# Two-layer macaron block: gated FFN, non-local and causal attention, low-rank experts

A Trainium2 kernel in Tile, and a series of changes to it. Each change is traced through the code, then its result is given.

The residual `x` stays in SBUF for 4096 tokens, cut into ten groups of one or two batches; each group passes an FFN and non-local attention, then an FFN, experts, causal attention and experts again. Every part is a generator that yields cost estimates, and a host loop interleaves one `main` FFN with side lines, so the code order of the instructions is fixed while the kernel is built. TensorE writes PSUM: `quad` takes four banks (scores in columns 0:384 of each bank, `po` in 384:512), the `pf` tiles three and `pm` one. ScalarE runs the activations, VectorE evacuates, reduces and adds residuals, and GpSimd does SBUF-only work. Semaphores derived from tile accesses order the engines, and the `left` counters limit how many lines hold a resource.

## The inputs

The reference program's inputs, by name, type and shape:

~~~text
L0_attn_x: float32 [16, 256, 128]
L0_attn_W_theta: float32 [32, 128]
L0_attn_W_phi: float32 [32, 128]
L0_attn_W_g: float32 [128, 128]
L0_ffn_w1_w: float32 [512, 128]
L0_ffn_w1_s: float32 [512]
L0_ffn_w2_w: float32 [512, 128]
L0_ffn_w2_s: float32 [512]
L0_ffn_h1_w: float32 [512, 512]
L0_ffn_h1_s: float32 [512]
L0_ffn_h2_w: float32 [512, 512]
L0_ffn_h2_s: float32 [512]
L0_ffn_w3_w: float32 [128, 512]
L0_ffn_w3_s: float32 [128]
L1_attn_W_Q: float32 [128, 128]
L1_attn_W_K: float32 [128, 128]
L1_attn_W_V: float32 [128, 128]
L1_attn_W_O: float32 [128, 128]
L1_ffn_Wr: float32 [8, 128]
L1_ffn_A: float32 [8, 64, 128]
L1_ffn_Bw: float32 [8, 128, 64]
~~~

## The kernel

This version passes the check below.

~~~python
import math
from collections import Counter
from contextlib import ExitStack
import numpy as np
import concourse.bass as bass
import concourse.tile as tile
from concourse import mybir
from concourse.masks import make_causal_mask, make_identity
from concourse._compat import with_exitstack
F32 = mybir.dt.float32
U32 = mybir.dt.uint32
AF = mybir.ActivationFunctionType
ALU = mybir.AluOpType
AX = mybir.AxisListType
PSUM = bass.MemoryType.PSUM
P = 128
B, S, D = 16, 256, 128
NT = B * S // P
GT = 4
TG = GT * P
PATIENCE = 3.0
BATCHES = [2] * 6 + [1] * 4
FIRST = [sum(BATCHES[:g]) for g in range(len(BATCHES))]
NG = len(BATCHES)
HID = 512
KC = HID // P
LAT = 32
NH, DK = 16, 8
NE, RANK = 8, 64
EPS = 1e-5
NEG = -1e30
@with_exitstack
def macaron_kernel(ctx: ExitStack, tc: tile.TileContext, a: dict, out: bass.AP):
    nc = tc.nc
    cst = ctx.enter_context(tc.tile_pool(name="cst", bufs=1))
    lnp = ctx.enter_context(tc.tile_pool(name="lnp", bufs=2))
    act = ctx.enter_context(tc.tile_pool(name="act", bufs=2))
    att = ctx.enter_context(tc.tile_pool(name="att", bufs=2))
    prb = ctx.enter_context(tc.tile_pool(name="prb", bufs=3))
    sml = ctx.enter_context(tc.tile_pool(name="sml", bufs=3))
    ps_s = ctx.enter_context(tc.tile_pool(name="ps_s", bufs=1, space=PSUM))
    ps_f = ctx.enter_context(tc.tile_pool(name="ps_f", bufs=3, space=PSUM))
    ps_m = ctx.enter_context(tc.tile_pool(name="ps_m", bufs=1, space=PSUM))
    quad = ps_s.tile([P, 4, TG], F32, name="quad")
    sc, po = quad[:, :, : 3 * P], quad[:, :, 3 * P :]
    x = cst.tile([P, NT, D], F32, name="x")
    xd = a["x"].rearrange("(n p) d -> p n d", p=P)
    def load_x(g):
        ts = slice(2 * FIRST[g], 2 * (FIRST[g] + BATCHES[g]))
        nc.sync.dma_start(x[:, ts, :], xd[:, ts, :])
    def load(name, shape, src, queue):
        t = cst.tile(shape, F32, name=name)
        queue.dma_start(t, src)
        return t
    load_x(0)
    w1T = load("w1T", [P, HID], a["w1T"], nc.scalar)
    w2T = load("w2T", [P, HID], a["w2T"], nc.scalar)
    s1 = load("s1", [P, KC], a["s1"], nc.gpsimd)
    s2 = load("s2", [P, KC], a["s2"], nc.gpsimd)
    g1s = load("g1s", [P, KC], a["g1s"], nc.gpsimd)
    g2s = load("g2s", [P, KC], a["g2s"], nc.gpsimd)
    h1T = load("h1T", [P, KC, HID], a["h1T"].rearrange("(k p) o -> p k o", p=P), nc.sync)
    load_x(1)
    h2T = load("h2T", [P, KC, HID], a["h2T"].rearrange("(k p) o -> p k o", p=P), nc.sync)
    w3s = load("w3s", [P, KC, D], a["w3T"].rearrange("(k p) o -> p k o", p=P), nc.sync)
    s3 = load("s3", [P, D], a["s3"].partition_broadcast(P), nc.sync)
    wth = load("wth", [LAT, D], a["wth"], nc.sync)
    wph = load("wph", [LAT, D], a["wph"], nc.sync)
    wgT = load("wgT", [P, D], a["wgT"], nc.sync)
    wrT = load("wrT", [P, NE], a["wrT"], nc.sync)
    ea = load("ea", [P, KC, D], a["ea"].rearrange("(c p) h -> p c h", p=P), nc.sync)
    ebT = load("ebT", [P, KC, D], a["ebT"].rearrange("(c p) h -> p c h", p=P), nc.sync)
    eid = load("eid", [P, KC], a["eid"], nc.sync)
    for g in range(2, NG):
        load_x(g)
    wqk = load("wqk", [P, 2, D], a["wqk"].rearrange("d (n k) -> d n k", n=2), nc.sync)
    wvT = load("wvT", [P, D], a["wvT"], nc.sync)
    wo = load("wo", [P, 2, D], a["wo"].rearrange("(h p) d -> p h d", p=P), nc.sync)
    cosT = load("cosT", [P, S], a["cosT"], nc.sync)
    sinT = load("sinT", [P, S], a["sinT"], nc.sync)
    qmask = load("qmask", [P, 2], a["qmask"], nc.sync)
    kmask = load("kmask", [P, 4], a["kmask"], nc.sync)
    kone = load("kone", [P, 4], a["kone"], nc.sync)
    mrow = load("mrow", [P, 2], a["mrow"], nc.sync)
    ident = cst.tile([P, P], F32, name="ident")
    make_identity(nc, ident)
    hident = cst.tile([P, P], F32, name="hident")
    nc.gpsimd.tensor_scalar(hident, ident, 0.5, None, ALU.mult)
    causal = cst.tile([P, P], F32, name="causal")
    make_causal_mask(nc, causal, NEG)
    vms, mxs = [], []
    for i in range(2):
        vm = cst.tile([P, GT, 4, 4, 32], F32, name=f"vm{i}")
        nc.gpsimd.memset(vm, 0.0)
        for j in range(4):
            o = 8 + 16 * (j % 2)
            nc.gpsimd.memset(vm.rearrange("p t r j c -> p (t r) j c")[:, :, j, o : o + DK], 1.0)
        vms.append(vm)
        mx = cst.tile([P, 2, P], F32, name=f"mx{i}")
        nc.gpsimd.memset(mx, 0.0)
        mxs.append(mx)
    mhalf = cst.tile([P, GT], F32, name="mhalf")
    nc.gpsimd.memset(mhalf, -0.5)
    pht = cst.tile([P, D], F32, name="pht")
    def fold_w3():
        for k in range(KC):
            nc.vector.scalar_tensor_tensor(w3s[:, k, :], w3s[:, k, :], 0.5, s3, ALU.mult, ALU.mult)
    def fold_rest():
        nc.gpsimd.tensor_scalar(ebT, ebT, 0.5, None, ALU.mult)
        pn = ps_m.tile([P, D], F32, name="pm")
        nc.tensor.matmul(pn, wph, wth, start=True, stop=True)
        nc.vector.tensor_scalar(pht, pn, 1.0 / math.sqrt(D), None, ALU.mult)
    def step(*chain, bank=None, until=None, take=(), free=(), after=None, exps=False):
        return dict(chain=chain, bank=bank, until=until, take=take, free=free, after=after, exps=exps, done=0.0)
    def normed(g):
        n, t0 = 2 * BATCHES[g], 2 * FIRST[g]
        yield step(("DVE", 0.44 * n), ("POOL", 1.3), ("DVE", 0.4 * n), take=("xn",))
        st = sml.tile([P, GT, 6], F32, name="st")
        mv = sml.tile([P, GT, 2], F32, name="mv")
        for t in range(n):
            nc.vector.bn_stats(st[:, t, :], x[:, t0 + t, :])
        for t in range(n):
            nc.vector.bn_aggr(mv[:, t, :], st[:, t, :])
        ve = sml.tile([P, GT], F32, name="ve")
        nc.gpsimd.tensor_scalar(ve[:, :n], mv[:, :n, 1], EPS, None, ALU.add)
        rstd = sml.tile([P, GT], F32, name="rstd")
        nc.gpsimd.tensor_tensor(rstd[:, :n], ve[:, :n], mhalf[:, :n], ALU.pow)
        xn = lnp.tile([P, GT, D], F32, name="xn", bufs=3)
        for t in range(n):
            nc.vector.tensor_scalar(
                xn[:, t, :], x[:, t0 + t, :], mv[:, t, 0:1], rstd[:, t : t + 1], ALU.subtract, ALU.mult
            )
        return xn
    def by_feature(g, xn, keep=False):
        n = 2 * BATCHES[g]
        yield step(
            ("PE", 0.15 * n), ("DVE", 0.17 * n), bank="m", until="DVE", take=("xnT",), free=() if keep else ("xn",)
        )
        pt = ps_m.tile([P, GT, P], F32, name="pm")
        for t in range(n):
            nc.tensor.transpose(pt[:, t, :], xn[:, t, :], ident)
        xnT = lnp.tile([P, TG], F32, name="xnT", bufs=6)
        nc.vector.tensor_copy(xnT[:, : n * P], pt[:, :n, :].rearrange("p t n -> p (t n)"))
        return xnT
    def add_residual(g, po):
        xs = x[:, 2 * FIRST[g] : 2 * (FIRST[g] + BATCHES[g]), :]
        nc.vector.tensor_tensor(xs, xs, po, ALU.add)
    xnTs = {}
    def ahead(g):
        xn = yield from normed(g)
        xnTs[g] = yield from by_feature(g, xn)
    def ffn(g):
        n = 2 * BATCHES[g]
        N = n * P
        yield step(("PE", 0.43 * n), ("ACT", 0.7), ("DVE", 0.8))
        xnT = xnTs.pop(g)
        h = act.tile([P, KC, TG], F32, name="h")
        for c in range(KC):
            if c > 0:
                yield step(
                    ("PE", 0.43 * n), ("ACT", 0.7), ("DVE", 0.8),
                    free=("xnT",) if c == KC - 1 else (),
                )
            pu = ps_f.tile([P, TG], F32, name="pf")
            pw = pu[:, N:] if 2 * N <= TG else ps_f.tile([P, TG], F32, name="pf")
            nc.tensor.matmul(pu[:, :N], w1T[:, c * P : (c + 1) * P], xnT[:, :N], start=True, stop=True)
            nc.tensor.matmul(pw[:, :N], w2T[:, c * P : (c + 1) * P], xnT[:, :N], start=True, stop=True)
            sil = act.tile([P, TG], F32, name="sil")
            nc.scalar.activation(sil[:, :N], pu[:, :N], AF.Silu, scale=s1[:, c : c + 1])
            nc.vector.scalar_tensor_tensor(
                h[:, c, :N], pw[:, :N], s2[:, c : c + 1], sil[:, :N], ALU.mult, ALU.mult
            )
        for w, s in ((h1T, g1s), (h2T, g2s)):
            nh = act.tile([P, KC, TG], F32, name="h")
            for c in range(KC):
                yield step(("PE", 0.43 * n))
                ph = ps_f.tile([P, TG], F32, name="pf")
                for k in range(KC):
                    if k == KC // 2:
                        yield step(("PE", 0.43 * n), ("ACT", 0.7))
                    nc.tensor.matmul(
                        ph[:, :N], w[:, k, c * P : (c + 1) * P], h[:, k, :N],
                        start=(k == 0), stop=(k == KC - 1),
                    )
                nc.scalar.activation(nh[:, c, :N], ph[:, :N], AF.Gelu, scale=s[:, c : c + 1])
            h = nh
        for t in range(n):
            yield step(("PE", 1.8), *([("DVE", 0.7)] if t == n - 1 else []), exps=True)
            if t == 0:
                po = ps_f.tile([P, TG], F32, name="pf")
            for k in range(KC):
                nc.tensor.matmul(
                    po[:, t * P : (t + 1) * P], h[:, k, t * P : (t + 1) * P], w3s[:, k, :],
                    start=(k == 0), stop=(k == KC - 1),
                )
        add_residual(g, po[:, :N].rearrange("p (t d) -> p t d", d=D))
    def nonlocal_attn(g):
        nb = BATCHES[g]
        xn = yield from normed(g)
        xnT = yield from by_feature(g, xn, keep=True)
        def product(lhs, rhs, name):
            pp = ps_m.tile([P, 2, D], F32, name="pm")
            for b in range(nb):
                if lhs is None:
                    for t in range(2):
                        v = xn[:, 2 * b + t, :]
                        nc.tensor.matmul(pp[:, b, :], v, v, start=(t == 0), stop=(t == 1))
                else:
                    nc.tensor.matmul(pp[:, b, :], lhs[:, b, :], rhs, start=True, stop=True)
            m = act.tile([P, 2, D], F32, name=name)
            nc.vector.tensor_copy(m[:, :nb], pp[:, :nb])
            return m
        yield step(("PE", 0.45 * nb), ("DVE", 0.2 * nb), bank="m", until="DVE", free=("xn",))
        gram = product(None, None, "gram")
        yield step(("PE", 0.22 * nb), ("DVE", 0.2 * nb), bank="m", until="DVE")
        m = product(gram, pht, "gph")
        yield step(("PE", 0.22 * nb), ("DVE", 0.2 * nb), bank="m", until="DVE")
        m = product(m, wgT, "eff")
        yield step(("PE", 0.45 * nb), ("DVE", 0.35 * nb), bank="m", until="DVE", free=("xnT",))
        po = ps_m.tile([P, GT, D], F32, name="pm")
        for t in range(2 * nb):
            nc.tensor.matmul(po[:, t, :], xnT[:, t * P : (t + 1) * P], m[:, t // 2, :], start=True, stop=True)
        add_residual(g, po[:, : 2 * nb, :])
    def first_tokens(nb, xnT):
        cls = act.tile([P, 2, P], F32, name="cls")
        nc.gpsimd.tensor_copy(
            cls[:, :nb], xnT.rearrange("p (b s) -> p b s", b=2)[:, :nb, 0:1].to_broadcast([P, nb, P])
        )
        return cls
    def gates(nb, cls):
        pl = ps_m.tile([P, nb, NE], F32, name="pm")
        for b in range(nb):
            nc.tensor.matmul(pl[:, b, :], cls[:, b, :], wrT, start=True, stop=True)
        lg = sml.tile([P, nb, NE], F32, name="lg")
        nc.vector.tensor_copy(lg, pl)
        mx = sml.tile([P, nb, 8], F32, name="mx")
        ix = sml.tile([P, nb, 8], U32, name="ix")
        for b in range(nb):
            nc.vector.max(mx[:, b, :], lg[:, b, :])
            nc.vector.max_index(ix[:, b, :], mx[:, b, :], lg[:, b, :])
        ixf = sml.tile([P, nb, 2], F32, name="ixf")
        nc.vector.tensor_copy(ixf, ix[:, :, 0:2])
        wt = sml.tile([P, nb, 2], F32, name="wt")
        nc.vector.tensor_tensor(wt, mx[:, :, 0:2], mx[:, :, 0:2][:, :, ::-1], ALU.subtract)
        ew = sml.tile([P, nb, 2], F32, name="ew")
        nc.scalar.activation(ew, wt, AF.Tanh, scale=0.5)
        gw = sml.tile([P, nb, 2], F32, name="gw")
        nc.vector.tensor_scalar(gw, ew, 0.5, 0.5, ALU.mult, ALU.add)
        eq = sml.tile([P, nb, 2, KC], F32, name="eq")
        flat = [P, nb * 2, KC]
        nc.vector.tensor_tensor(
            eq.rearrange("p b j c -> p (b j) c"), eid.unsqueeze(1).to_broadcast(flat),
            ixf.rearrange("p b j -> p (b j)").unsqueeze(2).to_broadcast(flat), ALU.is_equal,
        )
        ge = sml.tile([P, nb, 2, KC], F32, name="ge")
        nc.vector.tensor_tensor(
            ge.rearrange("p b j c -> p (b j) c"), eq.rearrange("p b j c -> p (b j) c"),
            gw.rearrange("p b j -> p (b j)").unsqueeze(2).to_broadcast(flat), ALU.mult,
        )
        gs = sml.tile([P, nb, KC], F32, name="gs")
        nc.vector.tensor_tensor(gs, ge[:, :, 0, :], ge[:, :, 1, :], ALU.add)
        return gs
    def experts(g):
        nb = BATCHES[g]
        xn = yield from normed(g)
        xnT = yield from by_feature(g, xn)
        yield step(("POOL", 0.5), take=("gb",))
        cls = first_tokens(nb, xnT)
        yield step(
            ("PE", 0.3 * nb), ("DVE", 2.5), ("ACT", 0.3), ("DVE", 1.2), ("POOL", 1.1 * nb), bank="m", until="PE"
        )
        gs = gates(nb, cls)
        gb = act.tile([P, KC, 2, D], F32, name="gb")
        for b in range(nb):
            nc.gpsimd.tensor_tensor(
                gb[:, :, b, :], ebT, gs[:, b, :].unsqueeze(2).to_broadcast([P, KC, D]), ALU.mult
            )
        yield step(("PE", 0.9 * nb), ("DVE", 0.25 * nb), bank="m", until="DVE", free=("gb",), take=("we",))
        pw = ps_m.tile([P, 2, D], F32, name="pm")
        for c in range(KC):
            nc.tensor.matmul(pw[:, :nb], ea[:, c, :], gb[:, c, :nb], start=(c == 0), stop=(c == KC - 1))
        we = act.tile([P, 2, D], F32, name="we")
        nc.vector.tensor_tensor(we[:, :nb], pw[:, :nb], hident.unsqueeze(1).to_broadcast([P, nb, D]), ALU.add)
        yield step(("PE", 0.45 * nb), ("DVE", 0.35 * nb), bank="m", until="DVE", free=("we", "xnT"))
        po = ps_m.tile([P, GT, D], F32, name="pm")
        for t in range(2 * nb):
            nc.tensor.matmul(po[:, t, :], xnT[:, t * P : (t + 1) * P], we[:, t // 2, :], start=True, stop=True)
        add_residual(g, po[:, : 2 * nb, :])
    def rotary(nb, xnT, n, dst):
        N = nb * S
        pq = ps_f.tile([P, TG], F32, name="pf")
        nc.tensor.matmul(pq[:, :N], wqk[:, n, :], xnT[:, :N], start=True, stop=True)
        rot = []
        for i, tab in enumerate((cosT, sinT)):
            t = att.tile([P, 2, S], F32, name=f"rot{i}", bufs=1)
            nc.vector.tensor_tensor(
                t[:, :nb], pq[:, :N].rearrange("p (b s) -> p b s", b=nb), tab.unsqueeze(1).to_broadcast([P, nb, S]),
                ALU.mult,
            )
            rot.append(t[:, :nb].rearrange("p b s -> p (b s)"))
        swp = att.tile([P, TG], F32, name="swp", bufs=1)
        nc.vector.stream_shuffle(swp[:, :N], rot[1], [i ^ 1 for i in range(32)])
        nc.gpsimd.tensor_tensor(dst[:, :N], rot[0], swp[:, :N], ALU.add)
    def attention(g):
        nb = BATCHES[g]
        N = nb * S
        xn = yield from normed(g)
        xnT = yield from by_feature(g, xn)
        yield step(("PE", 0.45 * nb), ("DVE", 1.1 * nb), ("POOL", 0.65 * nb), take=("rot",))
        kT = att.tile([P, TG], F32, name="kT", bufs=1)
        qT = att.tile([P, TG], F32, name="qT", bufs=1)
        rotary(nb, xnT, 1, kT)
        yield step(("PE", 0.45 * nb), ("DVE", 1.1 * nb), ("POOL", 0.65 * nb))
        rotary(nb, xnT, 0, qT)
        yield step(
            ("PE", 0.45 * nb), ("ACT", 2.0 * nb), ("DVE", 0.8 * nb), bank="m", until="ACT", take=("km",),
            free=("xnT", "rot"),
        )
        pv = ps_m.tile([P, GT, D], F32, name="pm")
        for t in range(2 * nb):
            nc.tensor.matmul(pv[:, t, :], xnT[:, t * P : (t + 1) * P], wvT, start=True, stop=True)
        vm = vms[g % 2]
        nc.scalar.copy(
            vm[:, : 2 * nb].rearrange("p t r (h j) (o c) -> p (t r h) (j o) c", j=2, c=DK)[:, :, 0:7:6, :],
            pv[:, : 2 * nb].rearrange("p t (n j c) -> p (t n) j c", j=2, c=DK),
        )
        km = att.tile([P, 4, TG], F32, name="km")
        for j in range(4):
            nc.scalar.activation(
                km[:, j, :N], kT[:, :N], AF.Identity, bias=kone[:, j : j + 1], scale=kmask[:, j : j + 1]
            )
        qz = att.tile([P, 2, TG], F32, name="qz")
        for v in range(2):
            nc.vector.tensor_scalar(qz[:, v, :N], qT[:, :N], qmask[:, v : v + 1], None, ALU.mult)
        qm = att.tile([P, 2, TG], F32, name="qm")
        def maxima(b, start):
            mx = mxs[(FIRST[g] + b) % 2]
            for j in range(4):
                yield step(("PE", 0.85), ("DVE", 3.4), bank="s", until="DVE", after=start)
                for t in range(2):
                    q0 = b * S + t * P
                    for r in range(4):
                        rows = slice(32 * r, 32 * r + 32)
                        nc.tensor.matmul(
                            sc[:, r, t * P : t * P + (t + 1) * P], qz[rows, j % 2, q0 : q0 + P],
                            km[rows, j, b * S : b * S + (t + 1) * P], start=True, stop=True,
                        )
                diag = sc.rearrange("p r (n k) -> p r n k", k=P)[:, :, 0::2, :]
                for t in range(2):
                    nc.vector.tensor_tensor(
                        diag[:, :, t, :], diag[:, :, t, :], causal.unsqueeze(1).to_broadcast([P, 4, P]), ALU.add
                    )
                for t in range(2):
                    o = 8 * ((j + 1) % 4)
                    nc.vector.tensor_reduce(
                        mx[:, t, :].rearrange("p (r c) -> p r c", c=32)[:, :, o],
                        sc[:, :, t * P : t * P + (t + 1) * P], AX.X, ALU.max, negate=True,
                    )
            yield step(("PE", 0.35), ("DVE", 1.0), bank="m", until="DVE")
            pt = ps_m.tile([P, 2, P], F32, name="pm")
            for t in range(2):
                nc.tensor.transpose(pt[:, t, :], mx[:, t, :], ident)
            for v in range(2):
                cols = slice(b * S, b * S + S)
                nc.vector.scalar_tensor_tensor(
                    qm[:, v, cols], pt.rearrange("p t q -> p (t q)"), mrow[:, v : v + 1], qz[:, v, cols],
                    ALU.mult, ALU.add,
                )
        def softmax(b, j):
            for t in range(2):
                k0 = b * S + t * P
                for r in range(4):
                    rows = slice(32 * r, 32 * r + 32)
                    nc.tensor.matmul(
                        sc[:, r, t * S : t * S + S - t * P], km[rows, j, k0 : k0 + P],
                        qm[rows, j % 2, k0 : b * S + S], start=True, stop=True,
                    )
            pr = prb.tile([P, 4, 3 * P], F32, name="pr")
            nc.scalar.activation(pr, sc, AF.Exp)
            diag = pr.rearrange("p r (n k) -> p r n k", k=P)[:, :, 0::2, :]
            for t in range(2):
                nc.gpsimd.affine_select(
                    out=diag[:, :, t, :], in_=diag[:, :, t, :], pattern=[[0, 4], [1, P]], compare_op=ALU.is_ge,
                    fill=0.0, base=0, channel_multiplier=-1,
                )
            return pr
        def values(b, j, pr):
            for t, n in ((0, 0), (0, 1), (1, 1)):
                for r in range(4):
                    c = (t + n) * P
                    nc.tensor.matmul(
                        po[32 * r : 32 * r + 32, j // 2 * 2 + n, :], vm[:, 2 * b + t, r, j, :],
                        pr[:, r, c : c + P],
                        start=(j % 2 == 0 and t == 0), stop=(j % 2 == 1 and t == n),
                        skip_group_check=True,
                    )
        def output(b):
            den = att.tile([P, 16, 32], F32, name="den", bufs=1)
            nc.vector.transpose(den.rearrange("p (n m) c -> p n (m c)", n=4), po)
            rec = att.tile([P, 16, 2], F32, name="rec")
            nc.vector.reciprocal(rec, den[:, :, 8::16])
            inv = att.tile([P, 2, S], F32, name="inv", bufs=1)
            nc.vector.transpose(
                inv.rearrange("p h (n c) -> p (h n) c", c=32),
                rec.unsqueeze(3).to_broadcast([P, 16, 2, 16]),
            )
            oT = att.tile([P, 2, S], F32, name="oT")
            nc.vector.tensor_tensor(
                oT.rearrange("p h (n q) -> p (h n) q", n=2), po, inv.rearrange("p h (n q) -> p (h n) q", n=2), ALU.mult
            )
            return oT
        def project(b, oT):
            py = ps_m.tile([P, 2, D], F32, name="pm")
            for t in range(2):
                for h in range(2):
                    nc.tensor.matmul(
                        py[:, t, :], oT[:, h, t * P : (t + 1) * P], wo[:, h, :], start=(h == 0), stop=(h == 1)
                    )
            xs = x[:, 2 * (FIRST[g] + b) : 2 * (FIRST[g] + b) + 2, :]
            nc.vector.tensor_tensor(xs, xs, py, ALU.add)
        start = yield None
        for b in range(nb):
            yield from maxima(b, start)
        ready = yield None
        for b in range(nb):
            prs, made = {}, {}
            for j in range(5):
                if j < 4:
                    yield step(
                        ("PE", 0.85), ("ACT", 1.5), ("POOL", 1.35), bank="s", until="ACT", exps=True,
                        take=("po",) if j == 0 else (), after=ready,
                    )
                    prs[j] = softmax(b, j)
                    made[j] = yield None
                if j in (2, 4):
                    yield step(("PE", 1.6), after=made[j - 1])
                    values(b, j - 2, prs[j - 2])
                    values(b, j - 1, prs[j - 1])
            last = b == nb - 1
            yield step(("DVE", 2.6), free=("po", "km") if last else ("po",))
            oT = output(b)
            yield step(("PE", 0.9), ("DVE", 0.45), bank="m", until="DVE")
            project(b, oT)
    od = out.rearrange("(n p) d -> p n d", p=P)
    def store(g):
        yield step()
        ts = slice(2 * FIRST[g], 2 * (FIRST[g] + BATCHES[g]))
        nc.sync.dma_start(od[:, ts, :], x[:, ts, :])
    def chain(*parts):
        for p in parts:
            yield from p
    class Line:
        def __init__(self, gen, name):
            self.gen, self.name, self.last, self.before, self.over = gen, name, 0.0, 0.0, False
            self.tell(None)
        def tell(self, value):
            try:
                self.next = self.gen.send(value)
                while self.next is None:
                    self.next = self.gen.send(self.last)
            except StopIteration:
                self.next, self.over = None, True
    slots = [(0, 0), (0, 1)] + [p for g in range(NG) for p in ([(1, g)] + ([(0, g + 2)] if g + 2 < NG else []))]
    clock = dict.fromkeys(("PE", "ACT", "DVE", "POOL"), 0.0)
    bank = {"m": 0.0, "s": 0.0, "f": 0.0}
    left = Counter(xn=3, xnT=6, gb=2, we=2, rot=1, km=2, po=1)
    def begin(line):
        n = line.next
        if any(left[r] == 0 for r in n["take"]):
            return None
        t = line.last if n["after"] is None else n["after"]
        if n["exps"] and line is not main and not (main is None or main.next["exps"] or nsteps < 3):
            t += PATIENCE
        if line is main:
            t = line.before
        if n["bank"]:
            t = max(t, bank[n["bank"]])
        return t
    def issue(line):
        n = line.next
        t = line.last if n["after"] is None else n["after"]
        if line is main:
            t = line.before
        if n["bank"]:
            t = max(t, bank[n["bank"]])
        for e, us in n["chain"]:
            t = clock[e] = max(t, clock[e]) + us
            if e == n["until"]:
                bank[n["bank"]] = t
        for r in n["take"]:
            left[r] -= 1
        for r in n["free"]:
            left[r] += 1
        line.before, line.last = line.last, t
        line.tell(None)
    sides = []
    order = list(slots)
    main, main_is = None, None
    aheads = {g: None for g in range(NG)}
    started, nsteps = 0, 0
    while order or main or sides:
        if main is None and order:
            which, g = order[0]
            if (which, g) == slots[0]:
                first = Line(ahead(0), "ahead")
                while not first.over:
                    issue(first)
            if g in xnTs:
                order.pop(0)
                main, main_is = Line(ffn(g), "ffn"), (which, g)
                nsteps = 0
                if order and order[0][0] == 0:
                    sides.insert(0, Line(ahead(order[0][1]), "ahead"))
        ready = []
        for i, l in enumerate(sides):
            b = begin(l)
            if b is not None:
                ready.append((b, i, l))
        now = clock["PE"]
        soon = [r for r in ready if r[0] <= now + 0.05]
        if soon:
            line = min(soon, key=lambda r: r[1])[2]
        elif main is not None and (not ready or begin(main) <= max(now, min(r[0] for r in ready))):
            line = main
        else:
            line = min(ready, key=lambda r: r[:2])[2]
        issue(line)
        if line is main:
            nsteps += 1
            if nsteps == 2 and started == 0:
                started = 1
                fold_w3()
            elif nsteps == 8 and started == 1:
                started = 2
                fold_rest()
            if main.over:
                which, g = main_is
                t = main.last
                if which == 0:
                    new = Line(chain(nonlocal_attn(g), ahead(g)), "nonlocal")
                    sides.insert(0, new)
                else:
                    new = Line(chain(experts(g), attention(g), experts(g), store(g)), "rest")
                    sides.append(new)
                new.last = t
                main = None
        elif line.over:
            sides.remove(line)
def _tables():
    k = np.arange(DK // 2, dtype=np.float32)
    inv_freq = np.float32(10000.0) ** (np.float32(-2.0) * k / np.float32(DK))
    ang = (np.arange(S, dtype=np.float32)[:, None] * inv_freq.astype(np.float32)).astype(np.float32)
    f = np.arange(P)
    pair = (f % DK) // 2
    cos = np.cos(ang)[:, pair].T
    sin = np.sin(ang)[:, pair].T * np.where(f % 2 == 0, 1.0, -1.0)[:, None]
    head = f[:, None] // DK % 4
    qmask = (head % 2 == np.arange(2)[None, :]) / np.sqrt(np.float32(DK))
    kmask = head == np.arange(4)[None, :]
    kone = (head == (np.arange(4)[None, :] + 1) % 4) & (f[:, None] % DK == 0)
    mrow = head % 2 != np.arange(2)[None, :]
    eid = 2 * np.arange(KC)[None, :] + f[:, None] // RANK
    made = {"cosT": cos, "sinT": sin, "qmask": qmask, "kmask": kmask, "kone": kone, "mrow": mrow, "eid": eid}
    return {n: np.ascontiguousarray(v, dtype=np.float32) for n, v in made.items()}
def _by_half(w):
    out = np.zeros((2, 4, 2, 2, DK, D), np.float32)
    out[:, :, :, 0] = w.reshape(4, 2, 2, DK, D).transpose(1, 0, 2, 3, 4)
    return out.reshape(2 * P, D)
def _layout(i):
    cols = lambda s: s.reshape(KC, P).T
    qT, kT = i["L1_attn_W_Q"].T, i["L1_attn_W_K"].T
    return {
        "x": i["L0_attn_x"].reshape(B * S, D),
        "w1T": i["L0_ffn_w1_w"].T,
        "w2T": i["L0_ffn_w2_w"].T,
        "s1": cols(i["L0_ffn_w1_s"]),
        "s2": cols(i["L0_ffn_w2_s"]),
        "g1s": cols(i["L0_ffn_h1_s"]),
        "g2s": cols(i["L0_ffn_h2_s"]),
        "h1T": i["L0_ffn_h1_w"].T,
        "h2T": i["L0_ffn_h2_w"].T,
        "w3T": i["L0_ffn_w3_w"].T,
        "s3": i["L0_ffn_w3_s"],
        "wth": i["L0_attn_W_theta"],
        "wph": i["L0_attn_W_phi"],
        "wgT": i["L0_attn_W_g"].T,
        "wrT": i["L1_ffn_Wr"].T,
        "ea": i["L1_ffn_A"].reshape(NE * RANK, D),
        "ebT": i["L1_ffn_Bw"].transpose(0, 2, 1).reshape(NE * RANK, D),
        "wqk": np.concatenate([qT, kT], axis=1),
        "wvT": i["L1_attn_W_V"].T,
        "wo": _by_half(i["L1_attn_W_O"].T),
    }
def kernel(**inputs):
    import concourse.bacc as bacc
    from concourse.bass_utils import run_bass_kernel_spmd
    nc = bacc.Bacc("TRN2", target_bir_lowering=False, num_devices=1)
    arrays, aps = {}, {}
    laid = {**_layout({k: np.asarray(v) for k, v in inputs.items()}), **_tables()}
    for name, v in laid.items():
        v = np.ascontiguousarray(v)
        arrays[f"in_{name}_dram"] = v
        aps[name] = nc.dram_tensor(
            f"in_{name}_dram", v.shape, mybir.dt.from_np(v.dtype), kind="ExternalInput"
        ).ap()
    out = nc.dram_tensor("out_0_dram", (B * S, D), F32, kind="ExternalOutput").ap()
    with tile.TileContext(nc) as tc:
        macaron_kernel(tc, aps, out)
    r = run_bass_kernel_spmd(nc, [arrays], core_ids=[0])
    return r.results[0]["out_0_dram"].reshape(B, S, D)
~~~

## The check

Each version is built for the chip and then run in the instruction-level simulator with its race detector on. The run must end, and the outputs must be finite and agree with the reference within bounds. A version can fail by a data race (a PSUM bank conflict among them), a semaphore race, a deadlock, NaN or inf, wrong values, a read of memory that it has not written, or a refusal by the build. The simulator fills memory that was never written with NaN and refuses most reads of bytes that still belong to an earlier tile. Tile gives a tile its slot at its first write; tiles of one tag take their slots in the order in which the code first writes them, while other ready work may be reordered; a deadlock over slots is found when the kernel is built.

## Change 1, to the kernel above

~~~diff
--- before.py
+++ after.py
@@ -39,10 +39,9 @@
     prb = ctx.enter_context(tc.tile_pool(name="prb", bufs=3))
     sml = ctx.enter_context(tc.tile_pool(name="sml", bufs=3))
     ps_s = ctx.enter_context(tc.tile_pool(name="ps_s", bufs=1, space=PSUM))
-    ps_f = ctx.enter_context(tc.tile_pool(name="ps_f", bufs=3, space=PSUM))
+    ps_f = ctx.enter_context(tc.tile_pool(name="ps_f", bufs=2, space=PSUM))
     ps_m = ctx.enter_context(tc.tile_pool(name="ps_m", bufs=1, space=PSUM))
-    quad = ps_s.tile([P, 4, TG], F32, name="quad")
-    sc, po = quad[:, :, : 3 * P], quad[:, :, 3 * P :]
+    ps_o = ctx.enter_context(tc.tile_pool(name="ps_o", bufs=1, space=PSUM))
     x = cst.tile([P, NT, D], F32, name="x")
     xd = a["x"].rearrange("(n p) d -> p n d", p=P)
     def load_x(g):
@@ -162,8 +161,8 @@
                     free=("xnT",) if c == KC - 1 else (),
                 )
             pu = ps_f.tile([P, TG], F32, name="pf")
-            pw = pu[:, N:] if 2 * N <= TG else ps_f.tile([P, TG], F32, name="pf")
             nc.tensor.matmul(pu[:, :N], w1T[:, c * P : (c + 1) * P], xnT[:, :N], start=True, stop=True)
+            pw = ps_f.tile([P, TG], F32, name="pf")
             nc.tensor.matmul(pw[:, :N], w2T[:, c * P : (c + 1) * P], xnT[:, :N], start=True, stop=True)
             sil = act.tile([P, TG], F32, name="sil")
             nc.scalar.activation(sil[:, :N], pu[:, :N], AF.Silu, scale=s1[:, c : c + 1])
@@ -337,6 +336,7 @@
             mx = mxs[(FIRST[g] + b) % 2]
             for j in range(4):
                 yield step(("PE", 0.85), ("DVE", 3.4), bank="s", until="DVE", after=start)
+                sc = ps_s.tile([P, 4, TG], F32, name="sc")
                 for t in range(2):
                     q0 = b * S + t * P
                     for r in range(4):
@@ -345,7 +345,7 @@
                             sc[:, r, t * P : t * P + (t + 1) * P], qz[rows, j % 2, q0 : q0 + P],
                             km[rows, j, b * S : b * S + (t + 1) * P], start=True, stop=True,
                         )
-                diag = sc.rearrange("p r (n k) -> p r n k", k=P)[:, :, 0::2, :]
+                diag = sc[:, :, : 3 * P].rearrange("p r (n k) -> p r n k", k=P)[:, :, 0::2, :]
                 for t in range(2):
                     nc.vector.tensor_tensor(
                         diag[:, :, t, :], diag[:, :, t, :], causal.unsqueeze(1).to_broadcast([P, 4, P]), ALU.add
@@ -367,6 +367,7 @@
                     ALU.mult, ALU.add,
                 )
         def softmax(b, j):
+            sc = ps_s.tile([P, 4, TG], F32, name="sc")
             for t in range(2):
                 k0 = b * S + t * P
                 for r in range(4):
@@ -376,7 +377,7 @@
                         qm[rows, j % 2, k0 : b * S + S], start=True, stop=True,
                     )
             pr = prb.tile([P, 4, 3 * P], F32, name="pr")
-            nc.scalar.activation(pr, sc, AF.Exp)
+            nc.scalar.activation(pr, sc[:, :, : 3 * P], AF.Exp)
             diag = pr.rearrange("p r (n k) -> p r n k", k=P)[:, :, 0::2, :]
             for t in range(2):
                 nc.gpsimd.affine_select(
@@ -384,19 +385,18 @@
                     fill=0.0, base=0, channel_multiplier=-1,
                 )
             return pr
-        def values(b, j, pr):
-            for t, n in ((0, 0), (0, 1), (1, 1)):
+        def values(b, j, pr, po):
+            for t in range(2):
                 for r in range(4):
-                    c = (t + n) * P
                     nc.tensor.matmul(
-                        po[32 * r : 32 * r + 32, j // 2 * 2 + n, :], vm[:, 2 * b + t, r, j, :],
-                        pr[:, r, c : c + P],
-                        start=(j % 2 == 0 and t == 0), stop=(j % 2 == 1 and t == n),
+                        po[32 * r : 32 * r + 32, j // 2, t * P :], vm[:, 2 * b + t, r, j, :],
+                        pr[:, r, t * S : t * S + S - t * P],
+                        start=(j % 2 == 0 and t == 0), stop=(j % 2 == 1 and t == 1),
                         skip_group_check=True,
                     )
-        def output(b):
+        def output(b, po):
             den = att.tile([P, 16, 32], F32, name="den", bufs=1)
-            nc.vector.transpose(den.rearrange("p (n m) c -> p n (m c)", n=4), po)
+            nc.vector.transpose(den.rearrange("p n c -> p (n c)"), po.rearrange("p h q -> p (h q)"))
             rec = att.tile([P, 16, 2], F32, name="rec")
             nc.vector.reciprocal(rec, den[:, :, 8::16])
             inv = att.tile([P, 2, S], F32, name="inv", bufs=1)
@@ -405,9 +405,7 @@
                 rec.unsqueeze(3).to_broadcast([P, 16, 2, 16]),
             )
             oT = att.tile([P, 2, S], F32, name="oT")
-            nc.vector.tensor_tensor(
-                oT.rearrange("p h (n q) -> p (h n) q", n=2), po, inv.rearrange("p h (n q) -> p (h n) q", n=2), ALU.mult
-            )
+            nc.vector.tensor_tensor(oT, po, inv, ALU.mult)
             return oT
         def project(b, oT):
             py = ps_m.tile([P, 2, D], F32, name="pm")
@@ -430,15 +428,16 @@
                         ("PE", 0.85), ("ACT", 1.5), ("POOL", 1.35), bank="s", until="ACT", exps=True,
                         take=("po",) if j == 0 else (), after=ready,
                     )
+                    if j == 0:
+                        po = ps_o.tile([P, 2, S], F32, name="po")
                     prs[j] = softmax(b, j)
                     made[j] = yield None
-                if j in (2, 4):
-                    yield step(("PE", 1.6), after=made[j - 1])
-                    values(b, j - 2, prs[j - 2])
-                    values(b, j - 1, prs[j - 1])
+                if j > 0:
+                    yield step(("PE", 0.8), after=made[j - 1])
+                    values(b, j - 1, prs[j - 1], po)
             last = b == nb - 1
             yield step(("DVE", 2.6), free=("po", "km") if last else ("po",))
-            oT = output(b)
+            oT = output(b, po)
             yield step(("PE", 0.9), ("DVE", 0.45), bank="m", until="DVE")
             project(b, oT)
     od = out.rearrange("(n p) d -> p n d", p=P)
~~~

The change replaces `quad` with a rotating `sc` and a one-bank `po` from `ps_o`, cuts `ps_f` to two buffers, and issues `values` once per `j`. Two things are to be checked: whether each `start=True` matmul into `po` clears written bits only of sums needing no further accumulation, and whether two `pf` slots serve `ffn` and `rotary` without a circular wait.

`po` is `[P, 2, S]`, 2 KiB, a bank that no score matmul writes. By the Trainium skill's PSUM page, a start clears written bits over the bank on the quadrants written and keeps the data. In quadrant r, j = 0, t = 0 starts and writes columns 0:256; its t = 1 and both matmuls of j = 1 add there. The next start, j = 2, t = 0, clears the bits of 0:256 after their last addition, since Tile keeps the accesses of one bank in code order and matmuls complete in issue order. Columns 256:512 then collect j = 2 and 3. `take=("po",)` admits one block until `output` is issued, so one slot is enough. Each `sc` is written and last read between two yields, so its one slot suffices too.

The banks are 4 for `sc`, 2 for `pf`, 1 for `pm` and 1 for `po`: eight. One `ffn` runs at a time, as `main`. `pu` and `pw` are consumed before its next yield; across a yield it leaves one `pf` tile open, `ph` or its output sum. `rotary` writes and reads `pq` inside one call. At every first write at most one other `pf` tile still awaits later code, so code order is itself a schedule that two slots serve, and no circle forms.

Verdict: it passes the check.

Result: the version passed the check.

## Change 2, to the kernel above

~~~diff
--- before.py
+++ after.py
@@ -241,11 +241,15 @@
         ixf = sml.tile([P, nb, 2], F32, name="ixf")
         nc.vector.tensor_copy(ixf, ix[:, :, 0:2])
         wt = sml.tile([P, nb, 2], F32, name="wt")
-        nc.vector.tensor_tensor(wt, mx[:, :, 0:2], mx[:, :, 0:2][:, :, ::-1], ALU.subtract)
+        nc.vector.tensor_tensor(wt, mx[:, :, 0:2], mx[:, :, 0:1].to_broadcast([P, nb, 2]), ALU.subtract)
         ew = sml.tile([P, nb, 2], F32, name="ew")
-        nc.scalar.activation(ew, wt, AF.Tanh, scale=0.5)
+        nc.scalar.activation(ew, wt, AF.Exp)
+        sm = sml.tile([P, nb], F32, name="sm")
+        nc.vector.tensor_reduce(sm, ew, AX.X, ALU.add)
+        rs = sml.tile([P, nb], F32, name="rs")
+        nc.vector.reciprocal(rs, sm)
         gw = sml.tile([P, nb, 2], F32, name="gw")
-        nc.vector.tensor_scalar(gw, ew, 0.5, 0.5, ALU.mult, ALU.add)
+        nc.vector.tensor_tensor(gw, ew, rs.unsqueeze(2).to_broadcast([P, nb, 2]), ALU.mult)
         eq = sml.tile([P, nb, 2, KC], F32, name="eq")
         flat = [P, nb * 2, KC]
         nc.vector.tensor_tensor(
~~~

The change computes the two gate weights in `gates` as an explicit softmax, with `Exp`, a sum and a reciprocal, in place of the `Tanh` form. Two things are to be checked: whether the broadcast of `mx[:, :, 0:1]` subtracts each batch's own largest logit from both entries of `wt`, and whether `sm` and `rs` hold one sum and reciprocal per batch, so that `gw` matches the reference weights.

`mx` is `[P, nb, 8]`, filled for each batch by `nc.vector.max(mx[:, b, :], lg[:, b, :])`; entries 0 and 1 are that batch's two largest logits, l0 ≥ l1. `mx[:, :, 0:1]` keeps the batch dimension, and `to_broadcast([P, nb, 2])` repeats only its last dimension. Each row of `wt` is therefore (0, d) with d = l1 − l0 ≤ 0, and no batch reads another's maximum. `Exp` gives 1 and a value no larger than 1, so nothing overflows.

`nc.vector.tensor_reduce(sm, ew, AX.X, ALU.add)` collapses the innermost pair, `[P, nb, 2]` into `[P, nb]`, so each batch gets its own 1 + e^d. This lies between 1 and 2, and the reciprocal in `rs` is finite. `rs.unsqueeze(2)` repeats it over the pair, and `gw` becomes 1/(1 + e^d) and e^d/(1 + e^d). The replaced lines computed 0.5 + 0.5·tanh(∓d/2), which are the same two numbers. Each tile from `wt` to `gw` is written once before its reader, Tile orders each dependency, and `ge` takes `gw` in the order of `ixf`.

Verdict: it passes the check.

Result: the version passed the check.

## Change 3, on top of change 2

~~~diff
--- before.py
+++ after.py
@@ -341,6 +341,7 @@
             mx = mxs[(FIRST[g] + b) % 2]
             for j in range(4):
                 yield step(("PE", 0.85), ("DVE", 3.4), bank="s", until="DVE", after=start)
+                sc = ps_s.tile([P, 4, TG], F32, name="sc")
                 for t in range(2):
                     q0 = b * S + t * P
                     for r in range(4):
@@ -436,9 +437,8 @@
                     )
                     prs[j] = softmax(b, j)
                     made[j] = yield None
-                if j in (2, 4):
-                    yield step(("PE", 1.6), after=made[j - 1])
-                    values(b, j - 2, prs[j - 2])
+                if j > 0:
+                    yield step(("PE", 0.8), after=made[j - 1])
                     values(b, j - 1, prs[j - 1])
             last = b == nb - 1
             yield step(("DVE", 2.6), free=("po", "km") if last else ("po",))
~~~

The change gives `maxima` its own `sc` tile from `ps_s` and calls `values` after each later `softmax` instead of in pairs. Two things are to be checked: whether the written bits of a `po` sum survive any `softmax` matmul issued between the two `values` calls that build it, and whether `quad`, the new `sc`, `ps_f` and `ps_m` together fit in PSUM.

In `softmax`, `sc` still names columns 0:384 of `quad`, and `po` is columns 384:512 of the same four banks. The loop now issues `softmax` for j = 1, `values` for 0, `softmax` for 2, `values` for 1. The Trainium skill's PSUM page says that a start matmul clears written bits over its whole 2 KiB bank on the quadrants it writes. `softmax` for 2 starts in every bank on all 128 partitions, so the open sum of j = 0 loses its bits. `values` for 1 has no start and overwrites that sum. This is a fault, but only an executed kernel can meet it.

The banks are counted earlier, when the kernel is built. `quad` is 4 × 512 × 4 bytes, four banks, and the new `sc` in `maxima` is a second tag of `ps_s` with four more. `ps_s` thus takes all eight. `ps_f` needs three banks of 2 KiB and `ps_m` one, twelve in total. `ps_f`, the next pool opened, has no bank left, so the build ends there and the lost sum is never computed.

Verdict: the build refuses it.

Result: the version was refused by the build.

~~~text
ValueError: Not enough space for pool "ps_f" with 6 kb per partition, max_allocated=0 in MemoryType.PSUM. There was 0 banks left
  Pool allocated at kernel.py:42
  line 612, in kernel: macaron_kernel(tc, aps, out)
~~~

## Change 4, on top of change 1

~~~diff
--- before.py
+++ after.py
@@ -240,11 +240,15 @@
         ixf = sml.tile([P, nb, 2], F32, name="ixf")
         nc.vector.tensor_copy(ixf, ix[:, :, 0:2])
         wt = sml.tile([P, nb, 2], F32, name="wt")
-        nc.vector.tensor_tensor(wt, mx[:, :, 0:2], mx[:, :, 0:2][:, :, ::-1], ALU.subtract)
+        nc.vector.tensor_tensor(wt, mx[:, :, 0:2], mx[:, :, 0:1].to_broadcast([P, nb, 2]), ALU.subtract)
         ew = sml.tile([P, nb, 2], F32, name="ew")
-        nc.scalar.activation(ew, wt, AF.Tanh, scale=0.5)
+        nc.scalar.activation(ew, wt, AF.Exp)
+        sm = sml.tile([P, nb], F32, name="sm")
+        nc.vector.tensor_reduce(sm, ew, AX.X, ALU.add)
+        rs = sml.tile([P, nb], F32, name="rs")
+        nc.vector.reciprocal(rs, sm)
         gw = sml.tile([P, nb, 2], F32, name="gw")
-        nc.vector.tensor_scalar(gw, ew, 0.5, 0.5, ALU.mult, ALU.add)
+        nc.vector.tensor_tensor(gw, ew, rs.unsqueeze(2).to_broadcast([P, nb, 2]), ALU.mult)
         eq = sml.tile([P, nb, 2, KC], F32, name="eq")
         flat = [P, nb * 2, KC]
         nc.vector.tensor_tensor(
~~~

The change replaces the `Tanh` form of the gate weights in `gates` with `Exp` of logits shifted by the maximum, divided by their sum. Two things are to be checked: whether `tensor_reduce` over `AX.X` sums only the two chosen experts of each batch into `sm`, and whether the added `sm` and `rs` tiles in `sml` get slots and are written before `gw` reads `rs`.

`ew` is `[P, nb, 2]`: the batch, then the two chosen experts. `AX.X` reduces the innermost axis, just as `maxima` reduces `[P, 4, k]` to four values per partition, so `sm[p, b]` adds the two entries of batch b alone. `wt` is (0, d) with d ≤ 0, since entry 0 of `mx` is the largest logit. `sm` is then 1 + e^d, never below 1, and `gw` is 1/(1 + e^d) and e^d/(1 + e^d), equal to the 0.5 + 0.5·tanh(∓d/2) of the version it starts from.

`sm` and `rs` are new tags of `sml` with three slots each. A tile holds at most 8 bytes per partition, padded to 32, so 2 × 3 × 32 = 192 bytes are added; all SBUF pools together stay under 200 KiB of about 208 KiB usable. Both tiles are first written and last read inside one `gates` call, which has no yield, so each tag has at most one open tile. `tensor_reduce` writes `sm`, `reciprocal` reads it and writes `rs`, and the multiply reads `rs`; Tile orders each of these dependencies, so `gw` reads finished values.

Verdict: it passes the check.

Result: the version passed the check.

## Change 5, to the kernel above

~~~diff
--- before.py
+++ after.py
@@ -432,9 +432,8 @@
                     )
                     prs[j] = softmax(b, j)
                     made[j] = yield None
-                if j in (2, 4):
-                    yield step(("PE", 1.6), after=made[j - 1])
-                    values(b, j - 2, prs[j - 2])
+                if j > 0:
+                    yield step(("PE", 0.8), after=made[j - 1])
                     values(b, j - 1, prs[j - 1])
             last = b == nb - 1
             yield step(("DVE", 2.6), free=("po", "km") if last else ("po",))
~~~

The change issues `values` for one `j` at a time, after the next `softmax` where there is one, instead of two at a time. Two things are to be checked: whether `made[j - 1]` and `prs[j - 1]` are set for every call of `values`, and whether `po` sums left open between two calls keep their written bits while `softmax` matmuls write `sc` in `quad`.

The new branch runs for j = 1 to 4 and reads index j − 1, which is 0 to 3. Iteration j − 1 sets both `prs` and `made` in its `if j < 4` branch. Each `values` call thus has its probabilities, and two `pr` tiles are live against three slots of `prb`.

`po` is columns 384:512 of the four banks whose columns 0:384 are `sc`. The order is now `softmax` 1, `values` 0, `softmax` 2, `values` 1. The Trainium skill's PSUM page says that a start matmul clears written bits over the 2 KiB bank on the quadrants written. `softmax` 2 starts in every bank r with 128 output partitions, so the bits of the j = 0 sum in banks 0 and 1 are cleared. `values` 1 has `start` false, finds clear bits and overwrites. Its `vm` block holds its ones at columns 24:32 and zeros at 8:16, so the j = 0 denominator becomes 0. No `softmax` of the block separates `values` 2 from 3, so that pair survives where no other line's `maxima` comes between. `nc.vector.reciprocal(rec, den[:, :, 8::16])` divides by zero in 8 of 32 entries per partition, and `rec` holds infinities.

Verdict: it produces NaN or inf.

Result: the version produced NaN or inf.

~~~text
NonfiniteError: rec_1374 has 16384 nonfinite elements, 25%
~~~
